# A change to a kernel

A Trainium2 kernel in raw Bass. Each change is traced through the code before it is run; then its result is given, and at the end why.

## The inputs

From the reference program:

~~~python
kernel_name = 'mk_adaln_attn_ffn_d1_seqx_r8_a2a8ef'
~~~

The reference program's inputs, by name, type and shape:

~~~text
x: float32 [64, 32, 512]
itok_B_0_15: int32 [64]
itok_B_2_6: int32 [64]
L0_cond_weights: float32 [16, 32, 32]
L0_attn_qkv_w: float32 [12288, 512]
L0_attn_out_w: float32 [512, 4096]
L0_attn_gate_w: float32 [4096, 512]
L0_attn_norm_w: float32 [4096]
L0_cond2_W_gate: float32 [1376, 512]
L0_cond2_W_up: float32 [1376, 512]
L0_cond2_W_down: float32 [512, 1376]
L0_cond2_A_gate: float32 [1, 16, 16, 512]
L0_cond2_B_gate: float32 [1, 16, 1376, 16]
L0_cond2_A_up: float32 [1, 16, 16, 512]
L0_cond2_B_up: float32 [1, 16, 1376, 16]
L0_cond2_A_down: float32 [1, 16, 16, 1376]
L0_cond2_B_down: float32 [1, 16, 512, 16]
L0_ffn_weight_real: float32 [512, 512]
L0_ffn_bias: float32 [512]
~~~

## The kernel

This version passes the check below. Parts that the changes do not touch are left out, as marked.

~~~python
from contextlib import ExitStack
import numpy as np
import concourse.bass as bass
from concourse import mybir
F32 = mybir.dt.float32
F32R = mybir.dt.float32r
I32 = mybir.dt.int32
U32 = mybir.dt.uint32
ALU = mybir.AluOpType
ACT = mybir.ActivationFunctionType
P = 128
BATCH, SEQ, HID = 64, 32, 512
TOK = BATCH * SEQ
KH = HID // P
NT = 512
NC = TOK // NT
TILES = TOK // P
TPC = NT // P
HEADS, D = 32, 128
CONDS, RANK = 16, 16
F = 1376
FC = -(-F // P)
EPS = 1e-5
HD = HEADS * D
FUNITS = FC * NC
GB = P // RANK
GT = GB * SEQ
NG = TOK // GT
GPC = NT // GT
FW_AT = [0, HID, 2 * HID, 3 * HID]
FP = len(FW_AT) - 1
HALF = TOK // 2
CPH = NC // 2
QUADS = HEADS // 4
SETS = 8 * QUADS
NSETS = 2 * SETS
P1, P5, P6, P2, P7, P3, P4 = range(7)
PLACE = [0, 1, 3, 2, 4, 5, 6]
ROLE = "bcbabcb"
G01, V0, V1, Q0, Q1, G23, Q2, Q3 = range(8)
GROUPS = [slice(0, 2), slice(2, 4), slice(4, 7)]
GROUP_OF = [0, 0, 1, 1, 2, 2, 2]
GROUP_END = [P5, P2, P4]
LEFT = [[(1, 0, "aa"), (1, 1, "bb"), (1, 2, "cc"), (2, 0, "de")],
# ... lines 45 to 48 left out
MIXED = [(c, k) for c in range(2) for k in range(4)]
UNITS = HEADS * NC
PAIRS = 2 * HEADS // 2
UPH = UNITS // 2
def wait(eng, sem, value):
    if not isinstance(value, int) or value > 0:
        eng.wait_ge(sem, value)
def ck(c):
    return slice(c * NT, (c + 1) * NT)
def col(n, w=P):
    return slice(n * w, (n + 1) * w)
def left_count(w):
    return w - 1
def sum_count(n):
    return n - 1
def released_by(w):
    return w - w % 8 + 2 if w % 8 in (1, 2) else w
def head_at(n):
    pos = n % 8
    if pos in (Q1, G23):
        return 4 * (n // 8) + pos - Q1
    if pos == Q3:
        return 4 * (n // 8) + 2
    if pos == G01 and n % SETS:
        return 4 * (n // 8) - 1
    return None
def outs_at(n):
    pos = n % 8
    if pos == Q2 or (pos == Q3 and (n + 1) % SETS):
        return 2 * (n // 8), pos - Q2
    if pos in (V0, V1) and n % SETS >= 8:
        return 2 * (n // 8) - 1, pos - V0
    return None
def outs_from(n):
    return P2 if n % 8 == V0 else P1
def qk_set(h):
    return 8 * (h // 4) + [Q0, Q1, Q2, Q3][h % 4]
def gate_set(h):
    return 8 * (h // 4) + (G01 if h % 4 < 2 else G23)
def build(nc, x_tok, x_t, cond_idx, rank_idx, consts, eye, cond_w, set_w, out_w, misc, a_w,
          ffn_w, b_w, bdown_w, lin_n, lin_t, bias, h_spill, x1_spill, out):
    with ExitStack() as ctx:
        def sem(name):
            return ctx.enter_context(nc.semaphore(name))
        def sb(name, shape, dt=F32, scope=ctx):
            return scope.enter_context(nc.sbuf_tensor(name, shape, dt))
        banks = [ctx.enter_context(nc.psum_tensor(f"bank{n}", [P, NT], F32)) for n in range(8)]
# ... lines 96 to 100 left out
        def bank_of(n, role):
            return banks[{"a": 2 - n % 2, "b": 3 * (n % 2), "c": 1 + n % 2}[role]]
        acc1 = sb("acc1", [P, KH, HALF])
        const = sb("const", [P, 2 + GB])
        cidx = sb("cidx", [P, TILES], I32)
        gidx = sb("gidx", [P, TILES], U32)
        ridx = sb("ridx", [P, NG], I32)
        fidx = sb("fidx", [P, 2, NG], U32)
        fstep = sb("fstep", [P, NG], U32)
        aidx = sb("aidx", [P, NG], U32)
        ones = sb("ones", [P, P])
        ident = sb("ident", [P, P])
        bias_sb = sb("bias_sb", [P, KH])
        alpha = sb("alpha", [P, KH])
        att = ExitStack()
        t_hi = sb("t_hi", [P, 7, 2, NT], F32R, att)
        t_lo = sb("t_lo", [P, 7, 2, NT], F32R, att)
        s_hi = sb("s_hi", [P, 2, 7, 2 * P], F32R, att)
        s_lo = sb("s_lo", [P, 2, 7, 2 * P], F32R, att)
        raw = sb("raw", [P, 2, 7, 2 * P], F32, att)
        vt = sb("vt", [P, HALF // P, 4 * D], F32, att)
        tg = sb("tg", [P, 2, 2, CPH, NT], F32, att)
        raw_o = sb("raw_o", [P, 2, HID], F32, att)
        qk = sb("qk", [P, 2, CPH, NT], F32, att)
        snap = sb("snap", [P, 3, NT], F32, att)
        sq = sb("sq", [P, 2, NT], F32, att)
        sq_acc = sb("sq_acc", [P, HALF], F32, att)
        t1 = sb("t1", [P, NT], F32, att)
        mb = sb("mb", [P, 2, 2, P + 1], F32, att)
        norm_scope = ExitStack()
        xst = sb("xst", [P, CPH, KH * NT], F32, norm_scope)
        norm_scope.close()
        mix_scope = ExitStack()
        hst = sb("hst", [P, 2 * KH, NT], F32, mix_scope)
        mixw = sb("mixw", [P, TILES, P], F32, mix_scope)
        gath = sb("gath", [P, TILES, SEQ], F32, mix_scope)
        mix_scope.close()
        go_hi = sb("go_hi", [P, 2, CPH, NT], F32R, att)
        go_lo = sb("go_lo", [P, 2, CPH, NT], F32R, att)
        wo_hi = sb("wo_hi", [P, 2, HID], F32R, att)
        wo_lo = sb("wo_lo", [P, 2, HID], F32R, att)
        sm = sb("sm", [P, CPH, NT], F32, att)
        att.close()
        x_tiles = acc1[:, :, :].rearrange("p k (a n) -> p (k a) n", n=HID)
        tg_flat = tg[:, 0].rearrange("p h c n -> p (h c) n")
# ... lines 146 to 151 left out
        t_from = [h_b11, h_t1, h_t2, h_b21, h_t3, h_b22, h_t4]
        raw_first = raw_o[:, :, :].rearrange("p a (b f) -> p (a b) f", f=2 * P)
        acc0 = sb("acc0", [P, KH, HALF])
        accs = [acc0, acc1]
        hx_hi = [sb("hx_hi0", [P, KH, HALF], F32R)]
        hx_lo = [sb("hx_lo0", [P, KH, HALF], F32R)]
        x_scope = ExitStack()
        xst1 = sb("xst1", [P, KH, HALF], F32, x_scope)
        x_scope.close()
        hx_hi.append(sb("hx_hi1", [P, KH, HALF], F32R))
        ag_scope = ExitStack()
        ag = sb("ag", [P, 4, 2 * HID], F32, ag_scope)
        ag_scope.close()
        hx_lo.append(sb("hx_lo1", [P, KH, HALF], F32R))
        rk_scope = ExitStack()
        rk = sb("rk", [P, 2, TOK], F32, rk_scope)
        rk_scope.close()
        rk_lo = sb("rk_lo", [P, 2, TOK], F32R)
        rk_hi = sb("rk_hi", [P, 2, TOK], F32R)
        lraw = sb("lraw", [P, 2, GPC, 3 * P])
        agt_scope = ExitStack()
        agt = sb("agt", [P, 2, 2 * HID], F32, agt_scope)
        agt_scope.close()
        bdg = [sb(f"bdg{n}", [P, GPC, HID]) for n in range(2)]
        sgft = sb("sgft", [P, 2, NT])
        sg, ft = sgft[:, 0, :], sgft[:, 1, :]
        fw_hi, fw_lo = [None, None], [None, None]
        fraw = sb("fraw", [P, FW_AT[-1]])
        fw_hi[0] = sb("fw_hi0", [P, FW_AT[-1]], F32R)
        fw_lo[0] = sb("fw_lo0", [P, FW_AT[-1]], F32R)
        td = sb("td", [P, TOK])
        fw_scope = ExitStack()
        fw_hi[1] = sb("fw_hi1", [P, FW_AT[-1]], F32R, fw_scope)
        fw_lo[1] = sb("fw_lo1", [P, FW_AT[-1]], F32R, fw_scope)
        fw_scope.close()
        lin_scope = ExitStack()
        lin_tt = sb("lin_tt", [P, KH, HID], F32, lin_scope)
        lin_scope.close()
        sgn = sb("sgn", [P, KH, HID], F32R)
        bdg.append(sb("bdg2", [P, GPC, HID]))
        lb_scope = ExitStack()
        lb_hi = sb("lb_hi", [P, 2, GPC, 2 * P], F32R, lb_scope)
        lb_lo = sb("lb_lo", [P, 2, GPC, 2 * P], F32R, lb_scope)
        lb_scope.close()
        res = sb("res", [P, 4, NT])
        la_hi = sb("la_hi", [P, 2, GPC * P], F32R)
# ... lines 198 to 200 left out
        lin_more = sb("lin_more", [P, HID])
        ag_late = sb("ag_late", [P, 2 * HID])
        y_lo = rk_lo[:, :, :].rearrange("p a (o n) -> p a o n", o=KH)
        y_hi = rk_hi[:, :, :].rearrange("p a (o n) -> p a o n", o=KH)
        lin_rows = [fraw[:, col(k, HID)] for k in range(KH - 1)] + [lin_more[:, :]]
        def in_half(c):
            return ck(c % CPH)
        def acc_at(c, k=slice(None)):
            return accs[c // CPH][:, k, in_half(c)]
        def hx_hi_at(c, k=slice(None)):
            return hx_hi[c // CPH][:, k, in_half(c)]
        def hx_lo_at(c, k=slice(None)):
            return hx_lo[c // CPH][:, k, in_half(c)]
        ld_small, ld_late = sem("ld_small"), sem("ld_late")
        ld_gath = [sem(f"ld_gath{c}") for c in range(NC)]
        ld_x = [sem(f"ld_x{h}") for h in range(4)]
        ld_raw = [sem(f"ld_raw{p}") for p in range(2)]
        ld_wo = sem("ld_wo")
        ld_m = [sem(f"ld_m{p}") for p in range(2)]
        ld_h, h_stored = [sem("ld_h0"), sem("ld_h1")], sem("h_stored")
        idx_done, mixw_zero = sem("idx_done"), sem("mixw_zero")
        mixw_done, mixw_more = sem("mixw_done"), sem("mixw_more")
        ld_first = sem("ld_first")
        mix_done, mix_out = sem("mix_done"), sem("mix_out")
        t_sum, t_hi_done, t_lo_done = sem("t_sum"), sem("t_hi_done"), sem("t_lo_done")
        s_sum, s_hi_done, s_lo_done = sem("s_sum"), sem("s_hi_done"), sem("s_lo_done")
        wo_hi_done, wo_lo_done = sem("wo_hi_done"), sem("wo_lo_done")
        p_done, snapped, joined, formed = sem("p_done"), sem("snapped"), sem("joined"), sem("formed")
        s_done, masked, o_done, sq_done, sq_added = (
            sem("s_done"), sem("masked"), sem("o_done"), sem("sq_done"), sem("sq_added"))
        t1_done, goh_done, go_done = sem("t1_done"), sem("goh_done"), sem("go_done")
        out_done, out_acc = sem("out_done"), sem("out_acc")
        ld_xt = [sem(f"ld_xt{c}") for c in range(NC)]
        ss_done, ms_done, rec_done, rstd_done = sem("ss_done"), sem("ms_done"), sem("rec_done"), sem("rstd_done")
        nrm_done, x1_done, x1_hi, x1_lo = sem("nrm_done"), sem("x1_done"), sem("x1_hi"), sem("x1_lo")
        x1_stored, ld_acc0 = sem("x1_stored"), sem("ld_acc0")
        ones_set = sem("ones_set")
        ld_ag = [sem(f"ld_ag{n}") for n in range(5)]
        ridx_done, rk_hi_done, rk_lo_done = sem("ridx_done"), sem("rk_hi_done"), sem("rk_lo_done")
        fidx_done, fidx_seen, at_done, at_copied = sem("fidx_done"), sem("fidx_seen"), sem("at_done"), sem("at_copied")
        rank_done, rank_masked, facc_zero = sem("rank_done"), sem("rank_masked"), sem("facc_zero")
        ld_f = [sem(f"ld_f{p}") for p in range(FP)]
        ld_lw = [sem(f"ld_lw{p}") for p in range(2)]
        lbh_done, lbl_done, lah_done, lal_done = sem("lbh_done"), sem("lbl_done"), sem("lah_done"), sem("lal_done")
        la_done, td_done, td_acc = sem("la_done"), sem("td_done"), sem("td_acc")
        fh_done, fl_done = sem("fh_done"), sem("fl_done")
        fg_done, fu_done, fo_done = sem("fg_done"), sem("fu_done"), sem("fo_done")
        fg_sil, fact_done, fah_done, fal_done, f_acc = sem("fg_sil"), sem("fact_done"), sem("fah_done"), sem("fal_done"), sem("f_acc")
        ld_bd = [sem(f"ld_bd{n}") for n in range(3)]
        ld_ln, ld_lt, sgn_done, alpha_done = sem("ld_ln"), sem("ld_lt"), sem("sgn_done"), sem("alpha_done")
        td_masked, bd_done, y_done, yh_done, yl0_done, yl_done = sem("td_masked"), sem("bd_done"), sem("y_done"), sem("yh_done"), sem("yl0_done"), sem("yl_done")
        lin_done, res_act, res_a, res_done = sem("lin_done"), sem("res_act"), sem("res_a"), sem("res_done")
        stored = [sem(f"stored{r}") for r in range(4)]
        def result_at(n, i):
            pos, r, c = n % 8, [0, 1, 0, 1][i], [0, 1, 1, 0][i]
            if pos in (V0, V1):
                at = TPC * c + 2 * (pos - V0)
                return vt[:, at:at + 2, col(r, 2 * D)]
            if pos in (G01, G23):
                return tg[:, int(pos == G23), r, c, :]
            return qk[:, r, c, :]
        def at_banks(g):
            return banks[0:2] if g < 4 else banks[6:8]
        def rank_bank(g):
            return banks[[2, 6, 2, 6, 4, 5, 4, 5][g]]
        def ag_at(g):
            return ag[:, g, :] if g < 4 else ag_late[:, :]
        def three(pe, dst, w_h, w_l, x_h, x_l, first, last, open_bank=False):
            pe.matmul(dst, w_h, x_h, start=first, stop=False, skip_group_check=open_bank)
            pe.matmul(dst, w_h, x_l, start=False, stop=False, skip_group_check=open_bank)
            return pe.matmul(dst, w_l, x_h, start=False, stop=last, skip_group_check=open_bank)
        block = ctx.enter_context(nc.Block())
        @block.sync
        def _(sp):
            def load_x(half, at):
                sp.dma_start(x_tiles[:, 4 * at:4 * at + 4, :], x_tok[:, 8 * half + 4 * at:8 * half + 4 * at + 4, :]
                             ).then_inc(ld_x[2 * half + at], 16)
            def load_raw(w):
                if w >= 3:
                    sp.wait_ge(s_lo_done, 3 * left_count(w - 2) + 3)
                sp.dma_start(raw[:, w % 2, 0:7:2, :], set_w[w % SETS]).then_inc(ld_raw[w % 2], 16)
            def load_wo(pair):
                if pair > 0:
                    sp.wait_ge(wo_lo_done, 2 * pair)
                sp.dma_start(raw_o[:, :, :], out_w[pair % 16]).then_inc(ld_wo, 16)
            def load_misc(pair):
                if pair >= 2:
                    sp.wait_ge(masked, 4 * (pair - 1))
                    sp.wait_ge(wo_lo_done, 2 * (pair - 1))
                sp.dma_start(mb[:, pair % 2], misc[pair % 16]).then_inc(ld_m[pair % 2], 16)
# ... lines 291 to 344 left out
            for c in range(CPH):
                sp.dma_start(acc0[:, :, ck(c)], x1_spill[c]).then_inc(ld_acc0, 16)
            for c in range(CPH, NC):
                sp.dma_start(xst1[:, :, in_half(c)], x_t[:, c, :].rearrange("p (k n) -> p k n", k=KH)
                             ).then_inc(ld_xt[c], 16)
# ... lines 350 to 361 left out
            for o in range(KH):
                sp.dma_start(lin_rows[o], lin_n[o]).then_inc(ld_ln, 16)
            sp.wait_ge(fo_done, KH * (FUNITS - NC))
            sp.dma_start(lin_tt[:, :, :], lin_t).then_inc(ld_lt, 16)
            for n in range(NC * KH):
                c, o = n // KH, n % KH
                sp.wait_ge(res_done, n + 1)
                sp.dma_start(out[o, :, ck(c)], res[:, n % 4, :]).then_inc(stored[n % 4], 16)
            for r in range(4):
                sp.wait_ge(stored[r], 16 * NC * KH // 4)
        @block.gpsimd
        def _(pool):
            def gather_mixing(c):
                for t in range(c * TPC, (c + 1) * TPC):
                    pool.indirect_dma_start(gath[:, t, :], None, cond_w,
                                            bass.IndirectOffsetOnAxis(ap=gidx[:, t:t + 1], axis=0)
                                            ).then_inc(ld_gath[c], 16)
            def sums(w):
                r = raw[:, w % 2]
                a11, s1, a12, s2, a21, s4, a22 = (r[:, i, :] for i in range(7))
                done = 4 * left_count(w)
                pool.wait_ge(ld_raw[w % 2], 16 * ((w + 1) // 2))
                pool.tensor_tensor(s1, a21, a22, ALU.add).then_inc(s_sum, 1)
                pool.wait_ge(s_sum, done + 1)
                pool.tensor_tensor(a21, a11, a21, ALU.subtract).then_inc(s_sum, 1)
                pool.tensor_tensor(s2, s1, a11, ALU.subtract).then_inc(s_sum, 1)
                pool.wait_ge(s_sum, done + 3)
                pool.tensor_tensor(s4, a12, s2, ALU.subtract).then_inc(s_sum, 1)
            def add_square(u):
                at = sq_acc[:, ck(u % CPH)]
                pool.wait_ge(sq_done, u + 1)
                if u % UPH < CPH:
                    if u >= UPH:
                        pool.wait_ge(nrm_done, CPH * 2)
                    pool.tensor_copy(at, sq[:, u % 2, :]).then_inc(sq_added, 1)
                else:
                    pool.wait_ge(sq_added, u - 1)
                    pool.tensor_tensor(at, at, sq[:, u % 2, :], ALU.add).then_inc(sq_added, 1)
            pool.wait_ge(idx_done, 1)
            gather_mixing(0)
            gather_mixing(1)
            sums(1)
            sums(2)
            gather_mixing(2)
            gather_mixing(3)
            pool.memset(ones[:, :], 1.0).then_inc(ones_set, 1)
            for n in range(NSETS):
                if n == SETS:
                    add_square(UPH - 3)
                    add_square(UPH - 2)
                    add_square(UPH - 1)
                elif n % SETS and head_at(n - 1) is not None:
                    add_square(2 * head_at(n - 1) + 1)
                if 3 <= n + 2 < NSETS:
                    sums(n + 2)
                if head_at(n) is not None:
                    add_square(2 * head_at(n))
            def gather_a(g):
                if g >= 5:
                    pool.wait_ge(at_done, g)
                pool.indirect_dma_start(ag_at(g), None, a_w,
                                        bass.IndirectOffsetOnAxis(ap=aidx[:, g:g + 1], axis=0)
                                        ).then_inc(ld_ag[min(g, 4)], 16)
            def gather_lora(slot, par, c):
                for g in range(GPC):
                    n = GPC * c + g
                    pool.indirect_dma_start(lraw[:, slot, g, :], None, b_w,
                                            bass.IndirectOffsetOnAxis(ap=fidx[:, par, n:n + 1], axis=0)
                                            ).then_inc(ld_lw[slot], 16)
            def gather_bdown(c):
                for g in range(GPC):
                    n = GPC * c + g
                    pool.indirect_dma_start(bdg[c % 3][:, g, :], None, bdown_w,
                                            bass.IndirectOffsetOnAxis(ap=aidx[:, n:n + 1], axis=0)
                                            ).then_inc(ld_bd[c % 3], 16)
            def split_x1(c):
                pool.wait_ge(x1_hi, c + 1)
                if c >= CPH:
                    pool.wait_ge(at_done, 4)
                pool.tensor_tensor(hx_lo_at(c), acc_at(c), hx_hi_at(c).bitcast(F32),
                                   ALU.subtract).then_inc(x1_lo, 1)
            def clear(c):
                pool.wait_ge(x1_lo, c + 1)
                pool.wait_ge(rank_done, GPC * (c + 1))
                pool.memset(acc_at(c), 0.0).then_inc(facc_zero, 1)
            pool.wait_ge(ridx_done, 3)
            pool.memset(fstep[:, :], 2 * CONDS * RANK).then_inc(fidx_done, 1)
            pool.wait_ge(p_done, 7 * NSETS)
            for g in range(4):
                gather_a(g)
            for u in range(UNITS - 3, UNITS):
                add_square(u)
            split_x1(0)
            pool.wait_ge(o_done, UNITS)
            pool.wait_ge(t1_done, UNITS)
            gather_lora(0, 0, 0)
            gather_lora(1, 0, 1)
            split_x1(1)
            gather_a(4)
            pool.wait_ge(sq_added, UNITS)
            pool.wait_ge(go_done, UNITS)
            pool.memset(td[:, 0:HALF], 0.0).then_inc(facc_zero, 1)
            clear(0)
            clear(1)
            def next_lora(m, j):
                u, c, par, f = 8 * m + j, j % 4, j // 4 % 2, 2 * m + j // 4
                pool.wait_ge(lbl_done, u - 1)
                pool.wait_ge(la_done, u - 1)
                if c == 0 and not (isinstance(f, int) and f < 2):
                    pool.tensor_tensor(fidx[:, par, :], fidx[:, par, :], fstep[:, :], ALU.add
                                       ).then_inc(fidx_done, 1)
                    pool.wait_ge(fidx_done, f)
                pool.sem_inc(fidx_seen, 1)
                gather_lora(j % 2, par, c)
            pool.wait_ge(fidx_done, 1)
            next_lora(0, 2)
            gather_a(5)
            gather_a(6)
            split_x1(2)
            gather_a(7)
            split_x1(3)
            next_lora(0, 3)
            pool.wait_ge(nrm_done, 2 * NC)
            pool.memset(td[:, HALF:TOK], 0.0).then_inc(facc_zero, 1)
            clear(2)
            clear(3)
            for j in range(4, 8):
                next_lora(0, j)
            pool.wait_ge(rank_done, NG)
            gather_bdown(0)
            gather_bdown(1)
            with pool.Fori(1, FUNITS // 8) as m:
                for j in range(8):
                    next_lora(m, j)
            for j in range(FUNITS % 8):
                next_lora(FUNITS // 8, j)
            pool.wait_ge(fo_done, KH * (FUNITS - NC))
            gather_bdown(2)
            pool.wait_ge(bd_done, KH)
            gather_bdown(3)
            for o in range(KH):
# ... lines 503 to 506 left out
        def _(pe):
            def mix(i, dst):
                c, k = MIXED[i % 8][0] + CPH * (i // 8), MIXED[i % 8][1]
                pe.wait_ge(ld_x[c], 16)
                pe.wait_ge(mixw_done, [2, 4, 8, 12][c])
                if c < CPH:
                    pe.wait_ge(mixw_more, 2 * c + 2)
                if i == 8:
                    pe.wait_ge(formed, 4)
                for t in range(TPC):
                    mm = pe.matmul(dst[:, col(t)], x_tiles[:, (c % CPH) * TPC + t, col(k)],
                                   mixw[:, c * TPC + t, :], start=True, stop=True)
                mm.then_inc(mix_done, 1)
            def product(n, j):
# ... lines 521 to 523 left out
                if j in (P1, P6, P7):
                    w = n - pos + 2 if pos in (V0, V1) else n
                    pe.wait_ge(s_lo_done, 3 * left_count(w) + GROUP_OF[j] + 1)
                if j == P1 and n >= 2:
# ... lines 528 to 541 left out
                if pos in (V0, V1):
                    for t in range(2):
                        at = col(2 * (pos - V0) + t)
                        for k in range(2):
                            w = n - pos + 1 + k
                            mm = three(pe, dst[:, col(t, 2 * P)], t_hi[:, j, k, at], t_lo[:, j, k, at],
                                       s_hi[:, w % 2, PLACE[j], :], s_lo[:, w % 2, PLACE[j], :],
                                       opens and t == 0 and k == 0, k == 1, True)
                else:
                    for k in range(2):
                        mm = three(pe, dst[:, :], s_hi[:, n % 2, PLACE[j], col(k)],
# ... lines 553 to 555 left out
            def first_sums(i, r, c, signals):
                pe.wait_ge(ld_first, 16)
                pe.wait_ge(mix_out, 4 * c + 4)
                for half in range(2):
                    for k in range(2):
                        mm = pe.matmul(banks[4 + i][:, :], raw_first[:, 2 * r + half, col(k)],
                                       mixed_at[2 * c + half][:, k, :], start=(half + k == 0),
                                       stop=(half + k == 2))
                mm.then_inc(p_done, signals)
            def score(h, c):
                u = 2 * h + c
                pe.wait_ge(formed, 4 * qk_set(h) + 4)
                wait(pe, masked, u)
                if u == UPH:
                    pe.wait_ge(ms_done, 1)
                for t in range(TPC):
                    for b in range(P // SEQ):
                        at = slice(t * P + b * SEQ, t * P + (b + 1) * SEQ)
                        mm = pe.matmul(bank_s[b * SEQ:(b + 1) * SEQ, col(t, SEQ)], qk[:, 1, c, at],
                                       qk[:, 0, c, at], start=True, stop=True)
                mm.then_inc(s_done, 1)
            def attend(h, c):
                u = 2 * h + c
                pe.wait_ge(masked, u + 1)
                pe.wait_ge(formed, 4 * (h // 4 * 8 + V1) + 4)
                wait(pe, t1_done, u)
                wait(pe, sq_done, u)
                if u == UPH:
                    pe.wait_ge(ms_done, 2)
                for t in range(TPC):
                    mm = pe.matmul(bank_o[:, col(t)], vt[:, TPC * c + t, col(h % 4)], sm[:, c, col(t)],
                                   start=True, stop=True)
                mm.then_inc(o_done, 1)
            def project_out(pair, c, n):
                g = (2 * pair + c) * KH + n
                pe.wait_ge(go_done, 4 * pair + 2 + c + 1)
                pe.wait_ge(wo_lo_done, 2 * pair + 2)
                wait(pe, out_acc, g - 1)
                if g < 2:
                    pe.wait_ge(mix_out, 4 * KH)
                for i in range(2):
                    mm = three(pe, bank_out[g % 2][:, :], wo_hi[:, i, col(n)], wo_lo[:, i, col(n)],
                               go_hi[:, i, c, :], go_lo[:, i, c, :], i == 0, i == 1)
                mm.then_inc(out_done, 1)
            def sum_squares(c, dst):
                pe.wait_ge(sq_added, UPH * (c // CPH + 1) - 1 + c % CPH)
                pe.wait_ge(ones_set, 1)
                if c % CPH == 0:
                    pe.wait_ge(masked, UPH * (c // CPH + 1))
                else:
                    pe.wait_ge(t1_done, UPH * (c // CPH + 1))
                pe.matmul(dst[:, :], ones[:, :], sq_acc[:, ck(c % CPH)], start=True, stop=True
                          ).then_inc(ss_done, 1)
            def after(n, j):
# ... lines 610 to 614 left out
                if n in (V0, V1) and j < KH:
                    i = 8 + KH * (n - V0) + j
                    pe.wait_ge(mix_out, max(i - 1, 8))
                    mix(i, bank_out[i % 2])
                if h is not None and j == P2:
# ... lines 620 to 623 left out
            def tail(half):
# ... lines 625 to 634 left out
                if half == 0:
                    product(n, P1)
                else:
                    transpose_a(0)
                attend(last, 1)
# ... lines 640 to 650 left out
                sum_squares(2 * half + 1, bank_o)
                if half == 1:
                    transpose_a(2)
                    rank(1)
                    transpose_a(3)
                    rank(2)
                    transpose_la(0, 0, 1)
                    rank(3)
            def transpose_la(u, slot, chunk_loads):
                pe.wait_ge(ld_lw[slot], 16 * GPC * chunk_loads)
                wait(pe, lal_done, u)
                for g in range(GPC):
                    mm = pe.transpose(bank_v[:, col(g)], lraw[:, slot, g, col(2)], ident[:, :])
                mm.then_inc(la_done, 1)
            def transpose_a(g):
                if g == 0:
                    pe.wait_ge(formed, 4 * NSETS)
                    pe.wait_ge(ld_late, 48)
                pe.wait_ge(ld_ag[min(g, 4)], 16 * max(g - 3, 1))
                wait(pe, at_copied, 2 * g)
                for m in range(2):
                    for k in range(KH):
                        mm = pe.transpose(at_banks(g)[m][:, col(k)], ag_at(g)[:, col(KH * m + k)], ident[:, :])
                mm.then_inc(at_done, 1)
            def rank(g):
                pe.wait_ge(at_copied, 2 * g + 2)
                if g < 4:
                    pe.wait_ge(ld_acc0, 16 * CPH)
                else:
                    pe.wait_ge(x1_done, 2 * (g // GPC) + 2)
                if g >= 2:
                    pe.wait_ge(rank_masked, g - 1)
                if g == 1:
                    pe.wait_ge(out_acc, 2 * UNITS)
                for m in range(2):
                    for k in range(KH):
                        mm = pe.matmul(rank_bank(g)[:, col(m, GT)], agt[:, g % 2, col(KH * m + k)],
# ... lines 688 to 716 left out
            def down_ranks(u, j):
                pe.wait_ge(fal_done, u + 1)
                pe.wait_ge(lal_done, u + 1)
                wait(pe, td_acc, u)
                for g in range(GPC):
                    mm = three(pe, bank_g[:, col(g, GT)], la_hi[:, j % 2, col(g)], la_lo[:, j % 2, col(g)],
                               fa_hi[:, col(g, GT)], fa_lo[:, col(g, GT)], True, True)
                mm.then_inc(td_done, 1)
# ... lines 725 to 727 left out
                def downs():
                    for n in range(KH):
                        g = KH * (u - 1) + n
                        if n == 0 and (u - 1) % 4 == 0:
                            pe.wait_ge(fl_done, FP * bf + FP)
                        wait(pe, f_acc, g - 3)
                        at = slice(FW_AT[2] + n * P, FW_AT[2] + (n + 1) * P)
                        three(pe, bank_f[n][:, :], fw_hi[bpar][:, at], fw_lo[bpar][:, at],
                              fa_hi[:, :], fa_lo[:, :], True, True).then_inc(fo_done, 1)
# ... lines 737 to 757 left out
            transpose_a(4)
            for g in range(4, NG):
                if g + 1 < NG:
                    transpose_a(g + 1)
                rank(g)
            pe.wait_ge(rank_masked, NG)
            for u in range(2, FUNITS):
                funit(u)
            def bdown(c):
                pe.wait_ge(td_masked, c + 1)
                pe.wait_ge(ld_bd[c % 3], 16 * GPC * (c // 3 + 1))
                for o in range(KH):
# ... lines 770 to 774 left out
                    for g in range(GPC):
                        mm = pe.matmul(bank_bd[n % 3][:, col(g, GT)], bdg[c % 3][:, g, col(o)],
                                       td[:, col(GPC * c + g, GT)], start=True, stop=True)
                    mm.then_inc(bd_done, 1)
            pe.wait_ge(lal_done, FUNITS)
# ... lines 780 to 784 left out
            def linear(c):
                pe.wait_ge(yl_done if c else yl0_done, KH * max(c, 1))
                for o in range(KH):
                    n = KH * c + o
                    if n >= 4:
                        pe.wait_ge(res_act, n - 3)
                    for k in range(KH):
                        pe.matmul(banks[4 + n % 4][:, :], sgn[:, k, col(o)], y_hi[:, c % 2, k, :],
                                  start=(k == 0), stop=False)
                        mm = pe.matmul(banks[4 + n % 4][:, :], sgn[:, k, col(o)], y_lo[:, c % 2, k, :],
                                       start=False, stop=(k == KH - 1))
                    mm.then_inc(lin_done, 1)
            bdown(NC - 1)
            pe.wait_ge(f_acc, KH * FUNITS)
            pe.wait_ge(sgn_done, KH)
            for c in range(NC):
                linear(c)
        @block.scalar
        def _(act):
            def mix_copy(i, src, dst):
                act.wait_ge(mix_done, i + 1)
                act.activation(dst, src[:, :], ACT.Copy).then_inc(mix_out, 1)
            def right_hi(half, j):
                if j in (P1, P2, P3):
                    if half:
                        act.wait_ge(ld_h[int(j != P1)], 32)
                    else:
                        act.wait_ge(mix_out, {P1: 2, P2: 4, P3: 8}[j])
                else:
                    act.wait_ge(t_sum, 4 * half + {P5: 1, P6: 2, P7: 3, P4: 4}[j])
                if half:
                    act.wait_ge(p_done, 7 * (SETS - 1) + j + 1)
                act.activation(t_hi[:, j], t_from[j][half], ACT.Copy).then_inc(t_hi_done, 1)
            def left_hi(w, g):
                act.wait_ge(s_sum, 4 * left_count(w) + [1, 3, 4][g])
                if w >= 3:
                    act.wait_ge(p_done, 7 * released_by(w - 2) + GROUP_END[g] + 1)
                act.activation(s_hi[:, w % 2, GROUPS[g], :], raw[:, w % 2, GROUPS[g], :], ACT.Copy
                               ).then_inc(s_hi_done, 1)
            def out_hi(pair):
                act.wait_ge(ld_wo, 16 * pair + 16)
                wait(act, out_done, 2 * KH * pair)
                if pair == 0:
                    act.wait_ge(mix_done, 4 * KH)
                act.wait_ge(ld_m[pair % 2], 16 * (pair // 2) + 16)
                for i in range(2):
                    act.activation(wo_hi[:, i, :], raw_o[:, i, :], ACT.Copy,
                                   scale=mb[:, pair % 2, i, P:P + 1]).then_inc(wo_hi_done, 1)
            def snap_copy(n, i):
                act.wait_ge(p_done, 7 * n + i + 1)
                if n >= 2:
                    act.wait_ge(joined, 3 * sum_count(n - 1) + i + 1)
                act.activation(snap[:, i, :], bank_of(n, "bcb"[i])[:, :], ACT.Copy).then_inc(snapped, 1)
            def form(n, i):
                pos = n % 8
                dst = result_at(n, i)
                func, scale = (ACT.Tanh, 0.5) if pos in (G01, G23) else (ACT.Silu, 1.0)
                if i < 3:
                    act.wait_ge(joined, 3 * sum_count(n) + i + 1)
                    src = dst
                else:
                    act.wait_ge(p_done, 7 * n + 7)
                    src = bank_of(n, "b")[:, :]
# ... lines 848 to 850 left out
            def square(u):
                act.wait_ge(o_done, u + 1)
                wait(act, sq_added, u - 1)
                act.activation(sq[:, u % 2, :], bank_o[:, :], ACT.Square).then_inc(sq_done, 1)
            def gate_hi(u):
                h, c = u // 2, u % 2
                pair = h // 2
                act.wait_ge(t1_done, u + 1)
                if pair > 0:
                    act.wait_ge(out_done, KH * (2 * (pair - 1) + c + 1))
                else:
                    act.wait_ge(h_stored, 64)
                if pair == PAIRS // 2:
                    act.wait_ge(x1_done, 2 * CPH)
                act.activation(go_hi[:, h % 2, c, :], t1[:, :], ACT.Copy).then_inc(goh_done, 1)
            def form_first(i):
                at = result_at(0, [0, 3, 2, 1][i])
                act.wait_ge(p_done, [1, 2, 3, 7][i])
                act.activation(at, banks[4 + i][:, :], ACT.Tanh, scale=0.5).then_inc(formed, 1)
            def mixing_more(c):
                ts = slice(c * TPC, (c + 1) * TPC)
                act.wait_ge(mixw_zero, 1)
                act.wait_ge(ld_gath[c], 16 * TPC)
                for b in range(2, 4):
                    rows = slice(SEQ * b, SEQ * (b + 1))
                    act.activation(mixw[rows, ts, rows], gath[rows, ts, :], ACT.Copy).then_inc(mixw_more, 1)
            def root(half):
                act.wait_ge(rec_done, 2 * half + 2)
                act.activation(sq_acc[:, :], sq_acc[:, :], ACT.Sqrt).then_inc(rstd_done, 1)
            def prepare(n, slot):
                for w, g, at in LEFT[n % 8]:
                    if at[0] == slot and n + w < NSETS:
                        left_hi(n + w, g)
            def mixed_out(n, i):
                if n in (V0, V1):
                    i += 8 + KH * (n - V0)
                    mix_copy(i, bank_out[i % 2], hst[:, i - 8, :])
            def first_set():
                def mixed(i):
                    mix_copy(i, banks[(i + 4) % 8], mixed_at[i // 2][:, i % 2, :])
# ... lines 891 to 910 left out
            def one_set(n):
                h, before = head_at(n), head_at(n - 1) if n % SETS else None
                if before is not None:
                    square(2 * before + 1)
                prepare(n, "_")
                if n != SETS:
# ... lines 917 to 923 left out
                    snap_copy(n, 1)
                else:
                    for j in (P6, P2, P7, P3):
                        right_hi(1, j)
# ... lines 928 to 969 left out
            def x1_his(c):
                if c < CPH:
                    act.wait_ge(ld_acc0, 16 * CPH)
                else:
                    act.wait_ge(x1_done, 2 * c + 2)
                act.activation(hx_hi_at(c), acc_at(c), ACT.Copy).then_inc(x1_hi, 1)
            def copy_at(g):
                act.wait_ge(at_done, g + 1)
                if g < 2:
                    act.wait_ge(go_done, UNITS)
                else:
                    act.wait_ge(rank_done, g - 1)
                for m in range(2):
                    act.activation(agt[:, g % 2, col(m, HID)], at_banks(g)[m][:, :], ACT.Copy
                                   ).then_inc(at_copied, 1)
            first_set()
            for n in range(1, NSETS):
                one_set(n)
                if n % SETS == SETS - 1:
                    tail(n // SETS)
            def ffn_hi(f, p, par):
                act.wait_ge(ld_f[p], 16 * f + 16)
                at = slice(FW_AT[p], FW_AT[p + 1])
                act.activation(fw_hi[par][:, at], fraw[:, at], ACT.Copy).then_inc(fh_done, 1)
            def ranks_hi(c):
                act.wait_ge(rank_masked, GPC * (c + 1))
                act.activation(rk_hi[:, :, ck(c)], rk[:, :, ck(c)], ACT.Copy).then_inc(rk_hi_done, 1)
            def lora_hi(u, slot, slot_loads):
                act.wait_ge(ld_lw[slot], 16 * GPC * slot_loads)
                act.activation(lb_hi[:, slot, :, :], lraw[:, slot, :, 0:2 * P], ACT.Copy).then_inc(lbh_done, 1)
                act.wait_ge(la_done, u + 1)
                act.activation(la_hi[:, slot, :], bank_v[:, 0:GPC * P], ACT.Copy).then_inc(lah_done, 1)
            def funit(i, j, ahead=True):
                u, c, par, f = 8 * i + j, j % 4, j // 4 % 2, 2 * i + j // 4
                act.wait_ge(fg_done, u + 1)
                wait(act, fact_done, u)
                act.activation(sg, bank_q[:, :], ACT.Silu).then_inc(fg_sil, 1)
                if ahead and c < FP:
                    ffn_hi(f + 1, c, 1 - par)
                if isinstance(u, int) and u == 0:
                    ranks_hi(1)
                    x1_his(2)
                if not (isinstance(i, int) and u == FUNITS - 1):
                    lora_hi(u + 1, (j + 1) % 2, 4 * i + (j + 1) // 2 + 1)
                act.wait_ge(fact_done, u + 1)
# ... lines 1015 to 1051 left out
            def y_his(c):
                for o in range(KH):
                    n = KH * c + o
                    act.wait_ge(y_done, n + 1)
                    if c >= 2 and o == 0:
                        act.wait_ge(lin_done, KH * (c - 1))
                    act.activation(y_hi[:, c % 2, o, :], acc_at(c, o), ACT.Copy).then_inc(yh_done, 1)
            y_his(0)
            for c in range(NC):
                if c + 1 < NC:
                    y_his(c + 1)
                if c == 0:
# ... lines 1064 to 1072 left out
        def _(dve):
# ... lines 1074 to 1077 left out
            def mixing_weights(c, parts):
                ts = slice(c * TPC, (c + 1) * TPC)
                dve.wait_ge(ld_gath[c], 16 * TPC)
                for b in range(parts):
                    rows = slice(SEQ * b, SEQ * (b + 1))
                    dve.tensor_copy(mixw[rows, ts, rows], gath[rows, ts, :]).then_inc(mixw_done, 1)
            def right_lo(half, j):
                dve.wait_ge(t_hi_done, 7 * half + j + 1)
                dve.tensor_tensor(t_lo[:, j], t_from[j][half], t_hi[:, j].bitcast(F32), ALU.subtract
                                  ).then_inc(t_lo_done, 1)
            def right_sum(half, i):
                dst, a, b = [(h_t1, h_b12, h_b11), (h_t2, h_b22, h_t1), (h_t3, h_b22, h_b12),
                             (h_t4, h_b21, h_t2)][i]
                if half:
                    dve.wait_ge(ld_h[0 if i == 0 else 1], 32)
                    dve.wait_ge(t_lo_done, 7 + [P1, P5, P1, P6][i] + 1)
                else:
                    dve.wait_ge(mix_out, 6 if i == 0 else 8)
                wait(dve, t_sum, 4 * half + i)
                dve.tensor_tensor(dst[half], a[half], b[half], ALU.subtract).then_inc(t_sum, 1)
            def left_lo(w, g):
                dve.wait_ge(s_hi_done, 3 * left_count(w) + g + 1)
                dve.tensor_tensor(s_lo[:, w % 2, GROUPS[g], :], raw[:, w % 2, GROUPS[g], :],
                                  s_hi[:, w % 2, GROUPS[g], :].bitcast(F32), ALU.subtract
                                  ).then_inc(s_lo_done, 1)
            def out_lo(pair):
                for i in range(2):
                    dve.wait_ge(wo_hi_done, 2 * pair + i + 1)
                    dve.scalar_tensor_tensor(out=wo_lo[:, i, :], in0=raw_o[:, i, :],
                                             scalar=mb[:, pair % 2, i, P:P + 1],
                                             in1=wo_hi[:, i, :].bitcast(F32), op0=ALU.mult,
                                             op1=ALU.subtract).then_inc(wo_lo_done, 1)
# ... lines 1110 to 1124 left out
            def mask(u):
                h, c = u // 2, u % 2
                m = mb[:, h // 2 % 2, h % 2, 0:P]
                dve.wait_ge(s_done, u + 1)
                dve.wait_ge(ld_m[h // 2 % 2], 16 * (h // 4) + 16)
                wait(dve, o_done, u - 1)
                dve.tensor_tensor(sm[:, c, :].rearrange("p (t b n) -> p t b n", t=TPC, n=SEQ),
                                  bank_s[:, 0:P].rearrange("p (t n) -> p t n", t=TPC).unsqueeze(2)
                                  .to_broadcast([P, TPC, P // SEQ, SEQ]),
                                  m.rearrange("p (b n) -> p b n", n=SEQ).unsqueeze(1)
                                  .to_broadcast([P, TPC, P // SEQ, SEQ]),
                                  ALU.mult).then_inc(masked, 1)
            def gate_value(u):
                h, c = u // 2, u % 2
                dve.wait_ge(sq_done, u + 1)
                dve.wait_ge(formed, 4 * gate_set(h) + 4)
                wait(dve, go_done, u)
                dve.scalar_tensor_tensor(out=t1[:, :], in0=tg[:, h // 2 % 2, h % 2, c, :], scalar=1.0,
                                         in1=bank_o[:, :], op0=ALU.add, op1=ALU.mult).then_inc(t1_done, 1)
            def gate_lo(u):
                h, c = u // 2, u % 2
                dve.wait_ge(goh_done, u + 1)
                dve.tensor_tensor(go_lo[:, h % 2, c, :], t1[:, :], go_hi[:, h % 2, c, :].bitcast(F32),
                                  ALU.subtract).then_inc(go_done, 1)
            def add_out(pair, c, n):
                g = (2 * pair + c) * KH + n
                at = acc1[:, n, ck(c)]
                dve.wait_ge(out_done, g + 1)
                if pair % (PAIRS // 2) == 0:
                    if pair:
                        dve.wait_ge(x1_stored, 16 * CPH)
                    dve.tensor_copy(at, bank_out[g % 2][:, :]).then_inc(out_acc, 1)
                else:
                    dve.tensor_tensor(at, at, bank_out[g % 2][:, :], ALU.add).then_inc(out_acc, 1)
            def mean(c, src):
                at = sq_acc[:, ck(c % CPH)]
                dve.wait_ge(ss_done, c + 1)
                dve.tensor_scalar(at, src[:, :], 4.0 / HD, EPS, ALU.mult, ALU.add).then_inc(ms_done, 1)
                dve.wait_ge(ms_done, c + 1)
                dve.reciprocal(at, at).then_inc(rec_done, 1)
            def scale_o(c, i):
                at = acc1[:, 2 * i:2 * i + 2, in_half(c)]
                dve.wait_ge(rstd_done, c // CPH + 1)
                dve.wait_ge(out_acc, KH * PAIRS * (c // CPH + 1))
                dve.tensor_tensor(at, at, sq_acc[:, in_half(c)].unsqueeze(1).to_broadcast([P, 2, NT]),
                                  ALU.mult).then_inc(nrm_done, 1)
            def add_x(c, i):
                at = acc1[:, 2 * i:2 * i + 2, in_half(c)]
                if c < CPH:
                    x = xst[:, c, :].rearrange("p (k n) -> p k n", k=KH)[:, 2 * i:2 * i + 2, :]
                else:
                    x = xst1[:, 2 * i:2 * i + 2, in_half(c)]
                dve.wait_ge(nrm_done, 2 * c + i + 1)
                dve.wait_ge(ld_xt[c], 16)
                dve.tensor_tensor(at, at, x, ALU.add).then_inc(x1_done, 1)
            def prepare(n, slot):
                for w, g, at in LEFT[n % 8]:
                    if at[1] == slot and n + w < NSETS:
                        left_lo(n + w, g)
            def added(n, after):
                if outs_at(n) and 0 <= after - outs_from(n) < KH:
                    add_out(*outs_at(n), after - outs_from(n))
# ... lines 1187 to 1307 left out
            def mask_ranks(g):
                dve.wait_ge(rank_done, g + 1)
                dve.tensor_tensor(rk[:, :, col(g, GT)].rearrange("p m (b s) -> p m b s", s=SEQ),
                                  rank_bank(g)[:, :].rearrange("p (m b s) -> p m b s", m=2, s=SEQ),
                                  const[:, 2:2 + GB].unsqueeze(1).unsqueeze(3).to_broadcast([P, 2, GB, SEQ]),
                                  ALU.mult).then_inc(rank_masked, 1)
            def norm(c):
                for i in range(2):
                    scale_o(c, i)
                for i in range(2):
                    add_x(c, i)
            def ranks_lo(c):
                dve.wait_ge(rk_hi_done, c + 1)
                dve.tensor_tensor(rk_lo[:, :, ck(c)], rk[:, :, ck(c)], rk_hi[:, :, ck(c)].bitcast(F32),
                                  ALU.subtract).then_inc(rk_lo_done, 1)
            def lora_lo(u, slot):
                dve.wait_ge(lbh_done, u + 1)
                dve.tensor_tensor(lb_lo[:, slot, :, :], lraw[:, slot, :, 0:2 * P],
                                  lb_hi[:, slot, :, :].bitcast(F32), ALU.subtract).then_inc(lbl_done, 1)
                dve.wait_ge(lah_done, u + 1)
                dve.tensor_tensor(la_lo[:, slot, :], bank_v[:, 0:GPC * P],
                                  la_hi[:, slot, :].bitcast(F32), ALU.subtract).then_inc(lal_done, 1)
            def ffn_lo(f, p, par):
                dve.wait_ge(fh_done, FP * f + p + 1)
                at = slice(FW_AT[p], FW_AT[p + 1])
                dve.tensor_tensor(fw_lo[par][:, at], fraw[:, at], fw_hi[par][:, at].bitcast(F32),
                                  ALU.subtract).then_inc(fl_done, 1)
            def add_down(u, c, n):
                dve.wait_ge(fo_done, KH * u + n + 1)
                dve.tensor_tensor(acc_at(c, n), acc_at(c, n), bank_f[n][:, :], ALU.add).then_inc(f_acc, 1)
            def add_td(u, c):
                dve.wait_ge(td_done, u + 1)
                dve.tensor_tensor(td[:, ck(c)], td[:, ck(c)], bank_g[:, :], ALU.add).then_inc(td_acc, 1)
            def funit(i, j, ahead=True):
                u, c, par, f = 8 * i + j, j % 4, j // 4 % 2, 2 * i + j // 4
# ... lines 1343 to 1385 left out
            ranks_lo(3)
            dve.wait_ge(facc_zero, 2 + NC)
            with dve.Fori(0, FC // 2 - 1) as i:
                for j in range(2, 10):
                    funit(i, j)
            def mask_td(c):
                dve.wait_ge(td_acc, FUNITS - NC + c + 1)
                at = td[:, ck(c)].rearrange("p (g b s) -> p g b s", g=GPC, s=SEQ)
                half = const[:, 2:2 + GB].unsqueeze(1).unsqueeze(3).to_broadcast([P, GPC, GB, SEQ])
                dve.tensor_tensor(at, at, half, ALU.mult).then_inc(td_masked, 1)
            def add_bdown(c):
                for o in range(KH):
                    n = KH * c + o
                    dve.wait_ge(bd_done, n + 1)
                    dve.tensor_tensor(acc_at(c, o), acc_at(c, o), bank_bd[n % 3][:, :], ALU.add
                                      ).then_inc(y_done, 1)
# ... lines 1402 to 1412 left out
            def y_los(c):
                for o in range(KH):
                    n = KH * c + o
                    dve.wait_ge(yh_done, n + 1)
                    dve.tensor_tensor(y_lo[:, c % 2, o, :], acc_at(c, o),
                                      y_hi[:, c % 2, o, :].bitcast(F32), ALU.subtract).then_inc(yl_done, 1)
# ... lines 1419 to 1430 left out
def decay_masks():
    layer, layers = 1, 32
    base = np.float32(1.0 / 2.0 ** (8.0 / HEADS))
    factor = np.float32(1.0 - layer / (layers - 1 + 1e-05) + 1e-05)
    slope = base ** (np.arange(HEADS, dtype=np.float32) + 1) * factor
    diff = np.arange(SEQ)[None, :] - np.arange(SEQ)[:, None]
    one = np.where(diff >= 0, np.exp(-slope[:, None, None] * np.maximum(diff, 0)), 0.0) * 0.5
    full = np.zeros((HEADS, P, P), np.float32)
    for b in range(P // SEQ):
        full[:, b * SEQ:(b + 1) * SEQ, b * SEQ:(b + 1) * SEQ] = one
    return full
def kernel(**inputs):
# ... lines 1443 to 1447 left out
    def chunked(w):
        return np.asarray(w).reshape(-1, KH, P).transpose(2, 1, 0)
    def blocks(top, bottom):
        halves = [w.reshape(-1, 2, 2, P).transpose(1, 3, 2, 0) for w in (top, bottom)]
        return np.stack([halves[0][0], halves[0][1], halves[1][0], halves[1][1]], 1)
# ... lines 1453 to 1467 left out
    def padded(w, axis):
        shape = list(w.shape)
        shape[axis] = FC * P - F
        return np.concatenate([w, np.zeros(shape, w.dtype)], axis)
    def hidden(w):
        return padded(np.asarray(w), 0).reshape(FC, P, KH, P).transpose(0, 3, 2, 1).reshape(FC, P, HID)
# ... lines 1474 to 1476 left out
    def ranks(w):
        w = padded(np.asarray(w)[0], 1).transpose(0, 2, 1).reshape(CONDS * RANK, FC, P)
        return w.transpose(1, 0, 2).reshape(FC * CONDS * RANK, P)
# ... lines 1480 to 1502 left out
    args = {n: nc.dram_tensor(n + "_dram", a.shape, mybir.dt.from_np(a.dtype), kind="ExternalInput").ap()
            for n, a in arrays.items()}
    out = nc.dram_tensor("out_dram", (KH, P, TOK), F32, kind="ExternalOutput").ap()
    h_spill = nc.dram_tensor("h_spill_dram", (4, P, 2, NT), F32, kind="Internal").ap()
    x1_spill = nc.dram_tensor("x1_spill_dram", (CPH, P, KH, NT), F32, kind="Internal").ap()
# ... lines 1508 to 1512 left out
~~~

## The check

Each version is built for the chip and then run in the instruction-level simulator with its race detector on. The run must end, and the outputs must be finite and agree with the reference within bounds. A version can fail by a data race, a semaphore race, a deadlock, NaN or inf, wrong values, a read of memory that it has not written, or a refusal by the build. The simulator fills memory that was never written with NaN and refuses most reads of bytes that still belong to an earlier tile.

## Change 1, to the kernel above

~~~diff
--- before.py
+++ after.py
@@ -167,6 +167,9 @@
         rk = sb("rk", [P, 2, TOK], F32, rk_scope)
         rk_scope.close()
         rk_lo = sb("rk_lo", [P, 2, TOK], F32R)
+        more_scope = ExitStack()
+        ag_more = sb("ag_more", [P, 2, TOK], F32, more_scope)
+        more_scope.close()
         rk_hi = sb("rk_hi", [P, 2, TOK], F32R)
         lraw = sb("lraw", [P, 2, GPC, 3 * P])
         agt_scope = ExitStack()
@@ -235,7 +238,7 @@
         nrm_done, x1_done, x1_hi, x1_lo = sem("nrm_done"), sem("x1_done"), sem("x1_hi"), sem("x1_lo")
         x1_stored, ld_acc0 = sem("x1_stored"), sem("ld_acc0")
         ones_set = sem("ones_set")
-        ld_ag = [sem(f"ld_ag{n}") for n in range(5)]
+        ld_ag = [sem(f"ld_ag{n}") for n in range(NG)]
         ridx_done, rk_hi_done, rk_lo_done = sem("ridx_done"), sem("rk_hi_done"), sem("rk_lo_done")
         fidx_done, fidx_seen, at_done, at_copied = sem("fidx_done"), sem("fidx_seen"), sem("at_done"), sem("at_copied")
         rank_done, rank_masked, facc_zero = sem("rank_done"), sem("rank_masked"), sem("facc_zero")
@@ -264,7 +267,9 @@
         def rank_bank(g):
             return banks[[2, 6, 2, 6, 4, 5, 4, 5][g]]
         def ag_at(g):
-            return ag[:, g, :] if g < 4 else ag_late[:, :]
+            if g < 4:
+                return ag[:, g, :]
+            return [ag_late[:, :], td[:, HALF:TOK], ag_more[:, 1, HALF:TOK], ag_late[:, :]][g - 4]
         def three(pe, dst, w_h, w_l, x_h, x_l, first, last, open_bank=False):
             pe.matmul(dst, w_h, x_h, start=first, stop=False, skip_group_check=open_bank)
             pe.matmul(dst, w_h, x_l, start=False, stop=False, skip_group_check=open_bank)
@@ -417,11 +422,11 @@
                 if head_at(n) is not None:
                     add_square(2 * head_at(n))
             def gather_a(g):
-                if g >= 5:
-                    pool.wait_ge(at_done, g)
+                if g == NG - 1:
+                    pool.wait_ge(at_done, 5)
                 pool.indirect_dma_start(ag_at(g), None, a_w,
                                         bass.IndirectOffsetOnAxis(ap=aidx[:, g:g + 1], axis=0)
-                                        ).then_inc(ld_ag[min(g, 4)], 16)
+                                        ).then_inc(ld_ag[g], 16)
             def gather_lora(slot, par, c):
                 for g in range(GPC):
                     n = GPC * c + g
@@ -460,6 +465,8 @@
             gather_a(4)
             pool.wait_ge(sq_added, UNITS)
             pool.wait_ge(go_done, UNITS)
+            gather_a(5)
+            gather_a(6)
             pool.memset(td[:, 0:HALF], 0.0).then_inc(facc_zero, 1)
             clear(0)
             clear(1)
@@ -475,13 +482,11 @@
                 gather_lora(j % 2, par, c)
             pool.wait_ge(fidx_done, 1)
             next_lora(0, 2)
-            gather_a(5)
-            gather_a(6)
+            gather_a(7)
             split_x1(2)
-            gather_a(7)
             split_x1(3)
             next_lora(0, 3)
-            pool.wait_ge(nrm_done, 2 * NC)
+            pool.wait_ge(at_done, 6)
             pool.memset(td[:, HALF:TOK], 0.0).then_inc(facc_zero, 1)
             clear(2)
             clear(3)
@@ -666,7 +671,7 @@
                 if g == 0:
                     pe.wait_ge(formed, 4 * NSETS)
                     pe.wait_ge(ld_late, 48)
-                pe.wait_ge(ld_ag[min(g, 4)], 16 * max(g - 3, 1))
+                pe.wait_ge(ld_ag[g], 16)
                 wait(pe, at_copied, 2 * g)
                 for m in range(2):
                     for k in range(KH):
@@ -993,6 +998,8 @@
                 act.activation(fw_hi[par][:, at], fraw[:, at], ACT.Copy).then_inc(fh_done, 1)
             def ranks_hi(c):
                 act.wait_ge(rank_masked, GPC * (c + 1))
+                if c == 2:
+                    act.wait_ge(at_done, 7)
                 act.activation(rk_hi[:, :, ck(c)], rk[:, :, ck(c)], ACT.Copy).then_inc(rk_hi_done, 1)
             def lora_hi(u, slot, slot_loads):
                 act.wait_ge(ld_lw[slot], 16 * GPC * slot_loads)
~~~

### Trace

**Step 1. The hunks in order.**
- `ag_more` `[P, 2, TOK]` F32 is allocated after `rk_lo` and its scope closed, so `rk_hi`, of equal size, takes the same bytes.
- `ld_ag` grows from 5 to `NG` semaphores.
- `ag_at` sends g = 4 and 7 to `ag_late`, 5 to `td[:, HALF:TOK]`, and 6 to `ag_more[:, 1, HALF:TOK]`.
- `gather_a` waits on `at_done` 5 for g = 7 only, and increments `ld_ag[g]`.
- Gathers 5 and 6 move up, behind the waits on `sq_added` and `go_done`.
- Gather 7 moves before `split_x1(2)`; `nrm_done` 2*NC before the second `td` memset becomes `at_done` 6.
- `transpose_a` waits for `ld_ag[g]` at 16.
- `ranks_hi(2)` gains a wait on `at_done` 7.

**Step 2. Constants and offsets.** GB = 8, GT = 256, NG = 8, GPC = 2, HALF = 1024, UNITS = 128, UPH = 64, PAIRS = 32. Bytes per partition are counted from where `att` begins. `acc0` begins there too, since `att.close()` precedes it.

Old layout: `t_hi` 0–28672, `t_lo` to 57344, `s_hi` to 71680, `s_lo` to 86016, `raw` to 100352, `vt` to 116736, `tg` to 133120, `raw_o` to 137216, `qk` to 145408, `snap` to 151552, `sq` to 155648, `sq_acc` to 159744, `t1` to 161792.

New layout: `acc0` to 16384, `hx_hi0` to 32768, `hx_lo0` to 49152, `xst1`/`hx_hi1` to 65536, `ag`/`hx_lo1` to 81920, `rk`/`rk_lo` to 98304, `ag_more`/`rk_hi` to 114688, `lraw` to 120832, `agt`/`bdg` to 129024, `sgft` to 133120, `fraw` to 139264, `fw_hi0` to 145408, `fw_lo0` to 151552, `td` to 159744. Every size is a multiple of 32 bytes, so alignment moves none of these. The closed scope adds nothing to the total.

**Step 3. Gather 6 into `ag_more[:, 1, HALF:TOK]`.** The destination is 98304 + 8192 + 4096 = 110592 to 114688, which lies in the old `vt`. Could `attend` still be reading `vt`? Pool has already passed `pool.wait_ge(o_done, UNITS)`, which the last attend matmul increments, so those reads are finished. `vt` is written by `form`, whose body is partly left out, but `attend` waits for `formed` before reading. Closed by `o_done`.

**Step 4. `rk_hi` over gather 6's data.** Chunks 0 and 1 of `rk_hi` cover columns 0–1023 of each plane, outside the slice. Chunk 2 of plane 1 overlaps it. `act.wait_ge(at_done, 7)` means transposes 0 to 6 have completed, and transpose 6 is the only reader. Could that wait stall? `rank_masked` 6 needs `rank(5)`, and the PE loop issues `transpose_a(6)` before it, so no cycle appears. The call of `ranks_hi(3)` is in left-out lines; it additionally waits for `rank_masked` 8, and rank 7 needs all transposes copied. Closed.

**Step 5. Semaphores for the gathers.** Each `ld_ag[g]` now receives one increment of 16, and `transpose_a(g)` waits for 16, so no two transfers share a count. The named semaphores stay under the 256 on the core, of which some are reserved. Gather 7 reuses `ag_late`: `at_done` 5 means transpose 4 has read it. Gather 5 previously waited for that same value at a point before `split_x1(2)`, so Pool's blocking point there is no stricter. No hang is found here.

**Step 6. Gather 5 into `td[:, HALF:TOK]`.** The slice starts at 151552 + 4096 = 155648 and ends at 159744: exactly `sq_acc`. Who still uses `sq_acc` when Pool issues the gather? The waits before it include `sq_added` 128 and `go_done` 128 (with `o_done` and `t1_done` at 128 earlier).

`sq_added` 128 proves only that Pool's sums are complete. Afterwards come, for the second half:
- `sum_squares(3)`: `pe.wait_ge(sq_added, UPH * (c // CPH + 1) - 1 + c % CPH)` = 128, then a matmul that reads `sq_acc[:, ck(1)]`.
- `mean(3)`: after `ss_done` 4, DVE writes `sq_acc` with `tensor_scalar` and `reciprocal`.
- `root(1)`: after `rec_done` 4, ACT rewrites all of `sq_acc`.
- `scale_o(2, i)` and `scale_o(3, i)`: DVE reads `sq_acc` after `rstd_done` 2 and `out_acc` 256.

**Step 7. Could `go_done` 128 already lie behind those uses?** The DVE order of `gate_lo(127)` against `mean(3)` is in left-out lines, so that pair proves nothing. `scale_o` is decided by printed lines: it waits for `out_acc` KH*PAIRS*2 = 256. The last `out_acc` belongs to pair 31, c = 1, n = 3, whose `project_out` waits for `go_done` 4*31 + 2 + 1 + 1 = 128. So all `scale_o` calls for c = 2 and 3 come strictly after `go_done` reaches 128, the very value that releases the gather.

Does anything order the gather with them otherwise? `scale_o` waits on `rstd_done` and `out_acc`, neither of which follows `ld_ag[5]`: `root`, `mean` and `sum_squares` carry no such wait. In the other direction Pool waits on neither `nrm_done` past 4 nor `rstd_done` before `gather_a(5)`. Pool's intervening `gather_a(4)` adds no wait either. The DMA write into 155648–159744 and the DVE reads of the same bytes are therefore unordered.

**Step 8. The removed wait.** `pool.wait_ge(nrm_done, 2 * NC)` had held the first new write of `td[:, HALF:TOK]` until `scale_o(3, 1)` had read `sq_acc`; this agrees with the overlap in step 6. For the memset itself, `split_x1(3)` waits for `x1_hi` 4, which follows `x1_done` 8, which follows `nrm_done` 8. With `at_done` 6 for transpose 5, the memset is still ordered. The new earlier writer is not.

**Step 9. Remaining places.** The first memset, `td[:, 0:HALF]`, covers old `sq`, 151552–155648, and `sq_added` 128 closes it. Operand shapes fit: each gather destination is `[P, 1024]` F32, matching `ag_late`, and lies in SBUF, legal for an indirect DMA from Pool.

**Step 10. Weighing.** The one fault is gather 5 landing on `sq_acc` during the second half's normalisation. It is unordered on every schedule. Its consequences could also be wrong scales or a NaN from the square root of negative weights, but the race detector should meet the unordered overlap first. The forecast is a data race between the indirect DMA and the accesses to `sq_acc`.

Verdict before the run: it fails with a data race (chance of passing: 4 in 100).

### Result

The version failed with a data race.

~~~text
RaceCondition: Single-core race (core 0)
WRITE(td) without proper synchronization with prior op WRITE(sq_acc) which is DVE instruction #1515, but this WRITE is only synchronized with DVE instructions through #1511. The current op is SDMA packets on SWDGE queue 0 (qPoolDynamic) engines 0,1,2,3,4,5,6,7,8,9,10,11,12,13,14,15 (#25 on engine 0).
Prior Instruction I-28090 : DVE Reciprocal wait:S[ms_done]>=3 out=[dt.float32@sq_acc_set:[[1024, 128], [1, 512]]] in=[dt.float32@sq_acc_set:[[1024, 128], [1, 512]]]  update:S[rec_done]++1
Current Instruction I-1939 :  PL DMACopy out=[dt.float32@td_set+1024:[[2048, 128], [1, 1024]]] in=[dt.float32@a_w_dram_set:[[1024, 256], [1, 1024]], dt.uint32@aidx_set+5:[[8, 128], [1, 1]], R[Pool_last_index_1937]] queue=qPoolDynamic mode=Copy oob_is_err=True cce_op=AluOpType.bypass single_packet=False ant_dge_precooked=False  update:S[ld_ag5]+=16
~~~

## Trying a fix

Step 6 found this overlap: `td_set+1024` is `td[:, HALF:TOK]`, gather 5's destination on `sq_acc`. DVE #1515, the `reciprocal` waiting `ms_done` 3, belongs to `mean(2)`; Pool's waits cover DVE only through #1511. Gather 5 needs dead bytes: free `ag_more` plane 0 keeps it early.

~~~diff
--- before.py
+++ after.py
@@ -270,5 +270,5 @@
             if g < 4:
                 return ag[:, g, :]
-            return [ag_late[:, :], td[:, HALF:TOK], ag_more[:, 1, HALF:TOK], ag_late[:, :]][g - 4]
+            return [ag_late[:, :], ag_more[:, 0, HALF:TOK], ag_more[:, 1, HALF:TOK], ag_late[:, :]][g - 4]
         def three(pe, dst, w_h, w_l, x_h, x_l, first, last, open_bank=False):
             pe.matmul(dst, w_h, x_h, start=first, stop=False, skip_group_check=open_bank)
~~~

Gather 5 now fills 102400 to 106496, inside old `vt`, whose reads `o_done` 128 closes. Its reader, transpose 5, precedes `at_done` 7, which `ranks_hi(2)` awaits before writing `rk_hi` there. The `td` memset stays behind `nrm_done` 8 through `x1_done` and `x1_hi`. No space or semaphore is added. The remaining risk is a second race in left-out lines that the first hid, for instance around the earlier gathers; it looks small. Chance of passing: 88 in 100.

The patched version passed the check.

The run confirms that the destination was the whole fault the check met, and that no second race lay behind it; the patched version was not run on a chip. The patch cures the fault and keeps gathers 5 and 6 early. It gives up only `td` as a landing place. The change's `pool.wait_ge(at_done, 6)` stays, though transpose 5 no longer reads `td`; no run tested it alone.

## Why change 1 failed

Bytes reused by another engine need a wait that covers their last user; the rule comes from the code and the message. In the passing kernel, `pool.wait_ge(nrm_done, 2 * NC)` held the first write of that half of `td`. The Trainium skill's page "Trainium Architecture — The Big Picture" says that the engines run in parallel and synchronize only through semaphores, so on a chip the gather could overwrite the norm statistics (not run).

The trace in hindsight. Steps 6 and 7 decided it, and they hold in what decides: the byte sums recount to 155648–159744 and 4*31 + 2 + 1 + 1 to 128. Step 6's list of later uses omits `mean(2)`, which follows `ss_done` 3, for which `sum_squares(2)` needs `sq_added` 127. Step 7 rightly left the order of `gate_lo(127)` and `mean(3)`, which lies in left-out lines, and rested on `scale_o` instead. The patched version keeps gather 6's place, the new `ld_ag` semaphores and the `at_done` 7 wait, so the doubts closed in steps 3 to 5 are settled for the simulator. It also keeps the removal of the `nrm_done` wait, as step 8 allowed for the memset. Step 10's wrong scales or NaN were not run.

To carry over. When an early DMA is given a buffer laid over a closed scope, add up its byte range and find a wait that covers the last reader and writer of every old tensor there. A count for one stage, such as `go_done`, does not cover a later stage that still uses the bytes.
